# A change to a kernel

A Trainium2 kernel in Tile for eight cores. Each change is traced through the code before it is run; then its result is given, and at the end why.

## The inputs

From the reference program:

~~~python
kernel_name = 'mk_seq_postln_d1_jaxref_r8_49c300'
~~~

The reference program's inputs, by name, type and shape, before any split over the cores:

~~~text
L0_attn_x: bfloat16 [32, 256, 128]
L0_attn_wq: bfloat16 [128, 128]
L0_attn_wk: bfloat16 [128, 128]
L0_attn_wv: bfloat16 [128, 128]
L0_attn_wo: bfloat16 [128, 128]
L0_attn_bo: bfloat16 [128]
L0_ffn_w1_w: bfloat16 [512, 128]
L0_ffn_w1_s: bfloat16 [512]
L0_ffn_w2_w: bfloat16 [512, 128]
L0_ffn_w2_s: bfloat16 [512]
L0_ffn_h1_w: bfloat16 [512, 512]
L0_ffn_h1_s: bfloat16 [512]
L0_ffn_h2_w: bfloat16 [512, 512]
L0_ffn_h2_s: bfloat16 [512]
L0_ffn_w3_w: bfloat16 [128, 512]
L0_ffn_w3_s: bfloat16 [128]
~~~

## The kernel

This version passes the check below.

~~~python
import math
import numpy as np
import ml_dtypes
import concourse.bass as bass
import concourse.tile as tile
from concourse import mybir
from concourse.libnrt import ArmIdentity
from concourse.kernels.custom_comms.operand import get_peer_info
BF = mybir.dt.bfloat16
F32 = mybir.dt.float32
ALU = mybir.AluOpType
ACTF = mybir.ActivationFunctionType
ENG = mybir.EngineType
BRANCH = (ENG.PE, ENG.Activation, ENG.DVE, ENG.Pool, ENG.SP)
NB = 4
T = 256
H = 16
SHIFT = -10.0
DIAG = -14.0
EPS = 1e-5
REC_MIN, REC_MAX = 1e-33, 1e18
POOL_EMUL = (1, 3, 7)
POOL_EMUL_LAST = (1, 3, 5)
def input_shard_spec():
    return {"L0_attn_x": (("core_a", "core_b", "hbm"), None, None)}
def _bf(a):
    return np.asarray(a, np.float32).astype(ml_dtypes.bfloat16)
def _slopes():
    start = 2 ** (-2 ** (-(math.log2(H) - 3)))
    return np.array([start * start ** i for i in range(H)], np.float32).astype(np.float64)
def _split(v):
    hi = _bf(v).astype(np.float64)
    return hi, _bf(np.asarray(v, np.float64) - hi).astype(np.float64)
def _tables():
    s = _slopes()
    pos = np.arange(128)
    fq = np.zeros((128, 2, T))
    fk = np.zeros((128, T))
    for r in range(8):
        b = 16 * r + 8
        fk[b:b + 2, 128:] = pos
        fk[b + 2:b + 4, 128:] = 1
        fk[b + 4:b + 6, :128] = pos - 128
        fk[b + 6:b + 8, :128] = 1
        for g in range(2):
            sh = s[8 * g + r]
            hi, lo = _split(sh)
            fq[b, g, :128], fq[b + 1, g, :128] = -hi, -lo
            fq[b + 2, g, :128], fq[b + 3, g, :128] = _split(sh * (pos - 128) + SHIFT)
            fq[b + 4, g, 128:], fq[b + 5, g, 128:] = hi, lo
            fq[b + 6, g, 128:], fq[b + 7, g, 128:] = _split(-sh * pos + SHIFT)
            fq[b + 6, g, :128] = fq[b + 2, g, 128:] = DIAG
    dist = np.abs(pos[:, None] - pos[None, :])
    e = np.exp(SHIFT - DIAG - s[None, :, None] * dist[:, None, :])
    return _bf(np.concatenate([fk, fq.reshape(128, -1)], 1)), _bf(e.reshape(128, -1))
def kernel(tc, ins, outs):
    nc = tc.nc
    out = outs[0]
    feat_np, e_np = _tables()
    feat_d = nc.inline_tensor(feat_np, name="feat_c")
    e_d = nc.inline_tensor(e_np, name="e_c")
    x = ins["L0_attn_x"]
    with tc.sbuf_pool(name="const", bufs=1) as cp, \
         tc.sbuf_pool(name="work", bufs=1) as wp, \
         tc.psum_pool(name="ps", bufs=1) as pp:
        def mm():
            return pp.tile([128, 512], F32, name="mm", tag="mm", bufs=2)
        def mmb(tag="mm"):
            return pp.tile([128, 1024], BF, name="mmb" + tag, tag=tag, bufs=2)
        def big():
            return pp.tile([128, 2, 512], F32, name="s", tag="s", bufs=2)
        sched = {ENG.PE, ENG.Activation, ENG.DVE, ENG.Pool, ENG.SP}
        ident = cp.tile([128, 128], BF, name="ident")
        mask = cp.tile([128, 8], F32, name="mask")
        wqkvo = cp.tile([128, 4, 128], BF, name="wqkvo")
        xt = cp.tile([128, 8, 128], BF, name="xt")
        feat = cp.tile([128, 3 * T], BF, name="feat")
        ecst = cp.tile([128, H, 128], BF, name="ecst")
        w1T = cp.tile([128, 512], BF, name="w1T")
        w2T = cp.tile([128, 512], BF, name="w2T")
        h1T = cp.tile([128, 4, 512], BF, name="h1T")
        h2T = cp.tile([128, 4, 512], BF, name="h2T")
        h2F = cp.tile([128, 4, 512], BF, name="h2F")
        w3T = cp.tile([128, 4, 128], BF, name="w3T")
        w3n = cp.tile([128, 4, 128], BF, name="w3n")
        wqT = cp.tile([128, H, 16], BF, name="wqT")
        wkT = cp.tile([128, H, 16], BF, name="wkT")
        wvT = cp.tile([128, 128], BF, name="wvT")
        woT = cp.tile([128, 128], BF, name="woT")
        vaug = cp.tile([128, 8, H, 9], BF, name="vaug")
        zero2 = cp.tile([128, 2], F32, name="zero2")
        mhalf = cp.tile([128, 2], F32, name="mhalf")
        warm = cp.tile([128, 1], F32, name="warm")
        zeros = cp.tile([128, 512], BF, name="zeros")
        xb = cp.tile([128, 8, 128], F32, name="xb")
        xT = cp.tile([128, 1024], BF, name="xT")
        qs = cp.tile([128, NB, 2, T], BF, name="qs")
        ks = cp.tile([128, NB, 2, T], BF, name="ks")
        kblk = cp.tile([128, NB, 2, 8, T], BF, name="kblk")
        x1 = cp.tile([128, 8, 128], BF, name="x1")
        x1T = cp.tile([128, 1024], BF, name="x1T")
        y = [cp.tile([128, T], BF, name=f"y{b}") for b in range(NB)]
        every = [cp.tile([128, 8, T], BF, name=f"every{b}") for b in range(NB)]
        bo = cp.tile([128, 128], BF, name="bo")
        srow = {n: cp.tile([128, 512], BF, name=f"srow_{n}") for n in ("w1", "w2", "h2")}
        scol_raw = cp.tile([128, 2, 4], BF, name="scol_raw")
        scol = cp.tile([128, 2, 4], F32, name="scol")
        hA = [cp.tile([128, 4, T], BF, name=f"hA{b}") for b in range(NB)]
        hB = [cp.tile([128, 4, T], BF, name=f"hB{b}") for b in range(NB)]
        hC = [cp.tile([128, 4, T], BF, name=f"hC{b}") for b in range(NB)]
        s3 = cp.tile([128, 128], BF, name="s3")
        recs = cp.tile([128, NB, 2, H], F32, name="recs")
        okay = cp.tile([128, 128], BF, name="okay")
        ones = cp.tile([128, 1], BF, name="ones")
        count = cp.tile([1, 1], mybir.dt.int32, name="count")
        fq = feat[:, T:3 * T].rearrange("p (a c) -> p a c", a=2)
        fk = feat[:, 0:T]
        xr = x.rearrange("b (h p) d -> p (b h) d", p=128)
        er = e_d.rearrange("p (h c) -> p h c", h=H)
        def start():
            nc.sync.dma_start(out=xt[:, 0:2, :], in_=xr[:, 0:2, :])
            nc.scalar.dma_start(out=wqkvo[:, 1, :], in_=ins["L0_attn_wk"][:, :])
            nc.sync.dma_start(out=wqkvo[:, 0, :], in_=ins["L0_attn_wq"][:, :])
            nc.sync.dma_start(out=feat[:], in_=feat_d[:, :])
            nc.sync.dma_start(out=wqkvo[:, 2, :], in_=ins["L0_attn_wv"][:, :])
            nc.sync.dma_start(out=ecst[:, 0:8, :], in_=er[:, 0:8, :])
            nc.sync.dma_start(out=xt[:, 2:4, :], in_=xr[:, 2:4, :])
            nc.sync.dma_start(out=ecst[:, 8:16, :], in_=er[:, 8:16, :])
            nc.sync.dma_start(out=xt[:, 4:8, :], in_=xr[:, 4:8, :])
            nc.sync.dma_start(out=bo[:], in_=ins["L0_attn_bo"][None, :].broadcast_to([128, 128]))
            nc.sync.dma_start(out=wqkvo[:, 3, :], in_=ins["L0_attn_wo"][:, :])
            nc.vector.memset(zeros[:], 0.0)
            nc.vector.memset(warm[:], 0.0)
            nc.scalar.activation(out=warm[:], in_=warm[:], func=ACTF.Exp)
            nc.vector.memset(wkT[:], 0.0)
            nc.vector.memset(wqT[:], 0.0)
            nc.gpsimd.memset(ident[:], 0.0)
            nc.gpsimd.affine_select(out=ident[:], in_=ident[:], compare_op=ALU.not_equal, fill=1.0, base=0,
                                    pattern=[[-1, 128]], channel_multiplier=1)
            nc.gpsimd.memset(mask[:], 1.0)
            nc.gpsimd.affine_select(out=mask[:], in_=mask[:], compare_op=ALU.is_ge, fill=0.0, base=0,
                                    pattern=[[-16, 8]], channel_multiplier=1)
            nc.gpsimd.affine_select(out=mask[:], in_=mask[:], compare_op=ALU.is_ge, fill=0.0, base=15,
                                    pattern=[[16, 8]], channel_multiplier=-1)
            nc.vector.memset(kblk[:, 0, 1], 0.0)
            nc.gpsimd.memset(vaug[:, 0:2], 1.0)
            nc.gpsimd.memset(mhalf[:], -0.5)
            nc.gpsimd.memset(zero2[:], 0.0)
            nc.gpsimd.memset(ones[:], 1.0)
            nc.gpsimd.memset(kblk[:, 1].bitcast(F32), 0.0)
            nc.gpsimd.memset(vaug[:, 2:8], 1.0)
            nc.gpsimd.memset(kblk[:, 2].bitcast(F32), 0.0)
            nc.gpsimd.memset(kblk[:, 3].bitcast(F32), 0.0)
        scale_loads = [(t[:], ins[f"L0_ffn_{n}_s"][None, :].broadcast_to([128, 512])) for n, t in srow.items()]
        scale_loads += [(scol_raw[:, i, :], ins[f"L0_ffn_{n}_s"].rearrange("(m p) -> p m", p=128)) for i, n in enumerate(("h1", "h2"))]
        scale_loads += [(s3[:], ins["L0_ffn_w3_s"][None, :].broadcast_to([128, 128]))]
        scale_loads += [(w3n[:], ins["L0_ffn_w3_w"].rearrange("o (k c) -> o k c", k=4))]
        scale_loads = [scale_loads[i] for i in (0, 1, 3, 4, 2, 5, 6)]
        def scales(n, eng=None):
            for _ in range(n):
                o, i = scale_loads.pop(0)
                (nc.sync if eng is None else eng).dma_start(out=o, in_=i)
        def scale_prep():
            nc.gpsimd.tensor_copy(out=scol[:], in_=scol_raw[:])
        def xb_prep(b):
            nc.gpsimd.tensor_tensor(out=xb[:, 2 * b:2 * b + 2, :], in0=xt[:, 2 * b:2 * b + 2, :],
                                    in1=bo[:][:, None, :].broadcast_to([128, 2, 128]), op=ALU.add)
        def fold(t, s, out=None):
            nc.gpsimd.tensor_tensor(out=t if out is None else out, in0=t, in1=s, op=ALU.mult)
        wload = [(w1T[:], ins["L0_ffn_w1_w"][:, :]), (w2T[:], ins["L0_ffn_w2_w"][:, :])]
        wload += [(t[:, k, :], ins[f"L0_ffn_{n}_w"][:, k * 128:(k + 1) * 128]) for t, n in ((h1T, "h1"), (h2T, "h2")) for k in range(4)]
        wfold = [(w1T[:], srow["w1"][:]), (w2T[:], srow["w2"][:])]
        wfold += [(h2T[:, k, :], srow["h2"][:], h2F[:, k, :]) for k in range(4)]
        def weight_loads(n):
            for _ in range(min(n, len(wload))):
                o, i = wload.pop(0)
                nc.sync.dma_start(out=o, in_=i, transpose=True)
        def weight_folds(n):
            for _ in range(min(n, len(wfold))):
                fold(*wfold.pop(0))
        def load_xT(b0, b1, copy):
            p = mmb()
            n = 2 * (b1 - b0)
            for i in range(n):
                nc.tensor.transpose(p[:, i * 128:(i + 1) * 128], xt[:, 2 * b0 + i, :], ident[:])
            copy(xT[:, b0 * T:b1 * T], p[:, 0:n * 128])
        def proj(b, wT, g0, g1):
            p = mm()
            for g in range(g0, g1):
                nc.tensor.matmul(p[:, (g - g0) * T:(g - g0 + 1) * T], lhsT=wT[:, 8 * g:8 * g + 8, :].rearrange("p a c -> p (a c)"),
                                 rhs=xT[:, b * T:(b + 1) * T], start=True, stop=True)
            return p[:, 0:(g1 - g0) * T].rearrange("p (a c) -> p a c", a=g1 - g0)
        def q_proj(b, g0=0, g1=2):
            p = proj(b, wqT, g0, g1)
            nc.vector.tensor_tensor(out=qs[:, b, g0:g1, :], in0=p, in1=fq[:, g0:g1, :], op=ALU.add)
        def k_proj(b, g0=0, g1=2):
            p = proj(b, wkT, g0, g1)
            nc.vector.tensor_tensor(out=ks[:, b, g0:g1, :], in0=p, in1=fk[:, None, :].broadcast_to([128, g1 - g0, T]), op=ALU.add)
        def k_mask(eng, b, r, g0=0, g1=2):
            eng.tensor_scalar(out=kblk[:, b, g0:g1, r, :], in0=ks[:, b, g0:g1, :], scalar1=mask[:, r:r + 1], scalar2=None, op0=ALU.mult)
        def k_spread(b, g0=0, g1=2, r0=0):
            for r in range(r0, 8):
                nc.sync.dma_start(out=kblk[16 * r:16 * r + 16, b, g0:g1, r, :], in_=ks[16 * r:16 * r + 16, b, g0:g1, :])
        def v_proj(b):
            p = mm()
            for i in range(2):
                nc.tensor.matmul(p[:, i * 128:(i + 1) * 128], lhsT=xT[:, b * T + i * 128:b * T + (i + 1) * 128], rhs=wvT[:], start=True, stop=True)
            nc.vector.tensor_copy(out=vaug[:, 2 * b:2 * b + 2, :, 0:8], in_=p[:, 0:256].rearrange("p (t h d) -> p t h d", t=2, d=8))
        probs = {}
        avs = {}
        banks = {}
        def flip(b):
            return banks[b][:, 384:512].bitcast(BF)
        def scores(n):
            b, hp = divmod(n, 8)
            g, r0 = hp // 4, 2 * (hp % 4)
            s = big()
            for u in range(2):
                for jb in range(2):
                    nc.tensor.matmul(s[:, u, jb * T:(jb + 1) * T], lhsT=kblk[:, b, g, r0 + u, jb * 128:(jb + 1) * 128],
                                     rhs=qs[:, b, g, :], start=True, stop=True)
            p = wp.tile([128, 2, 4, 128], BF, name="p", tag="p", bufs=5)
            if n == 0:
                for u in range(2):
                    nc.scalar.activation(out=p[:, u].rearrange("p b c -> p (b c)"), in_=s[:, u, :], func=ACTF.Exp)
            else:
                nc.scalar.activation(out=p[:].rearrange("p a b c -> p (a b c)"), in_=s[:].rearrange("p a b -> p (a b)"), func=ACTF.Exp)
            probs[n] = p
        def emul(n):
            hp = n % 8
            d = probs[n][:, :, 0:4:3, :]
            if hp in (POOL_EMUL if n < 24 else POOL_EMUL_LAST):
                for u in range(2):
                    nc.gpsimd.tensor_tensor(out=d[:, u], in0=d[:, u], in1=ecst[:, 2 * hp + u, :][:, None, :].broadcast_to([128, 2, 128]), op=ALU.mult)
            else:
                nc.vector.tensor_tensor(out=d, in0=d, in1=ecst[:, 2 * hp:2 * hp + 2, :][:, :, None, :].broadcast_to([128, 2, 2, 128]), op=ALU.mult)
        def av(n):
            b, hp = divmod(n, 8)
            if hp == 0:
                banks[b] = pp.tile([128, 512], F32, name="av", tag="av", bufs=2)
                avs[b] = banks[b][:, 0:288].rearrange("p (i h d) -> p i h d", i=2, h=H)
            p = probs.pop(n)
            for u in range(2):
                h = 2 * hp + u
                for ib in range(2):
                    for jb in range(2):
                        nc.tensor.matmul(avs[b][:, ib, h, 0:9], lhsT=p[:, u, 2 * jb + ib, :], rhs=vaug[:, 2 * b + jb, h, :],
                                         start=(jb == 0), stop=(jb == 1))
        def layernorm_stats(r, n=2, neg=False):
            st = wp.tile([128, 2, 6], F32, name="st", tag="st", bufs=4)
            mv = wp.tile([128, 2, 2], F32, name="mv", tag="mv", bufs=4)
            ve = wp.tile([128, 2], F32, name="ve", tag="ve", bufs=4)
            rs = wp.tile([128, 2], F32, name="rs", tag="rs", bufs=4)
            for i in range(n):
                nc.vector.bn_stats(out=st[:, i, :], in_=r[:, i, :])
            for i in range(n):
                nc.vector.bn_aggr(out=mv[:, i, :], in_=st[:, i, :])
            nc.vector.tensor_scalar(out=ve[:, 0:n], in0=mv[:, 0:n, 1], scalar1=EPS, scalar2=None, op0=ALU.add)
            if neg:
                nm = wp.tile([128, 2], F32, name="nmean", tag="nmean", bufs=3)
                nc.gpsimd.tensor_tensor(out=nm[:], in0=zero2[:], in1=mv[:, :, 0], op=ALU.subtract)
            nc.gpsimd.tensor_tensor(out=rs[:, 0:n], in0=ve[:, 0:n], in1=mhalf[:, 0:n], op=ALU.pow)
            return (mv, rs, nm) if neg else (mv, rs)
        def layernorm_apply(r, mv, rs, dst):
            for i in range(len(dst)):
                nc.vector.tensor_scalar(out=dst[i], in0=r[:, i, :], scalar1=mv[:, i, 0:1], scalar2=rs[:, i:i + 1],
                                        op0=ALU.subtract, op1=ALU.mult)
        def layernorm_apply_act(r, mv, rs, negmean, dst, n=2):
            nm = wp.tile([128, 2], F32, name="nm", tag="nm", bufs=3)
            nc.gpsimd.tensor_tensor(out=nm[:], in0=negmean[:], in1=rs[:], op=ALU.mult)
            for i in range(n):
                nc.scalar.activation(out=dst[i], in_=r[:, i, :], func=ACTF.Identity, scale=rs[:, i:i + 1], bias=nm[:, i:i + 1])
        fin = {}
        def fin_norm(b):
            a = avs.pop(b)
            rec = recs[:, b]
            at = wp.tile([128, 2, H, 8], BF, name="at", tag="at", bufs=2)
            nc.vector.reciprocal(out=rec, in_=a[:, :, :, 8])
            nc.vector.tensor_tensor(out=at[:], in0=a[:, :, :, 0:8], in1=rec[:, :, :, None].broadcast_to([128, 2, H, 8]), op=ALU.mult)
            fin[b] = at
        def fin_transpose(b):
            at = fin.pop(b)
            pt = flip(b)
            for i in range(2):
                nc.tensor.transpose(pt[:, i * 128:(i + 1) * 128], at[:, i, :, :].rearrange("p h d -> p (h d)"), ident[:])
            atT = wp.tile([128, 256], BF, name="atT", tag="atT", bufs=2)
            nc.vector.tensor_copy(out=atT[:], in_=pt[:, 0:256])
            fin[b] = atT
        def fin_proj(b):
            atT = fin.pop(b)
            po = banks[b]
            for i in range(2):
                o = po[:, i * 128:(i + 1) * 128]
                nc.tensor.matmul(o, lhsT=atT[:, i * 128:(i + 1) * 128], rhs=woT[:], start=True, stop=True)
            fin[b] = po
        def fin_out(b):
            fin_proj(b)
            fin_stats(b)
        def fin_stats(b):
            po = fin.pop(b)
            r = wp.tile([128, 2, 128], F32, name="r", tag="r", bufs=2)
            nc.vector.tensor_tensor(out=r[:], in0=po[:, 0:256].rearrange("p (a c) -> p a c", a=2), in1=xb[:, 2 * b:2 * b + 2, :], op=ALU.add)
            fin[b] = (r, *layernorm_stats(r))
        def fin_apply(b):
            r, mv, rs = fin.pop(b)
            layernorm_apply(r, mv, rs, [x1[:, 2 * b + i, :] for i in range(2)])
        def fin_x1T(b, tag=None):
            p = mmb(tag) if tag else flip(b)
            for i in range(2):
                nc.tensor.transpose(p[:, i * 128:(i + 1) * 128], x1[:, 2 * b + i, :], ident[:])
            nc.vector.tensor_copy(out=x1T[:, b * T:(b + 1) * T].rearrange("p (i c) -> p i c", i=2), in_=p[:, 0:256].rearrange("p (c i) -> p i c", i=2))
        def glu_half(b, half, tag="mm"):
            xc = x1T[:, b * T:(b + 1) * T]
            t = wp.tile([128, 512], F32, name="gt", tag="gt", bufs=3)
            a = wp.tile([128, 512], F32, name="ga", tag="ga", bufs=2)
            u = []
            def mms(i, wT):
                if not u and tag == "s":
                    sb = big()
                    u.extend((sb[:, 0], sb[:, 1]))
                if len(u) == i:
                    u.append(pp.tile([128, 512], F32, name=f"u{tag}", tag=tag, bufs=2))
                for m in range(2):
                    mc = (2 * half + m) * 128
                    nc.tensor.matmul(u[i][:, m * T:(m + 1) * T], lhsT=wT[:, mc:mc + 128], rhs=xc, start=True, stop=True)
            def gate():
                mms(0, w1T)
                if tag == "s":
                    mms(1, w2T)
                nc.scalar.activation(out=t[:], in_=u[0][:, :], func=ACTF.Tanh, scale=0.5)
            def value():
                mms(1, w2T)
            def multiply():
                nc.vector.scalar_tensor_tensor(out=a[:], in0=t[:], scalar=1.0, in1=u[0][:, :], op0=ALU.add, op1=ALU.mult)
            def finish():
                nc.vector.scalar_tensor_tensor(out=hA[b][:, 2 * half:2 * half + 2, :].rearrange("p a c -> p (a c)"), in0=u[1][:, :], scalar=0.5,
                                               in1=a[:], op0=ALU.mult, op1=ALU.mult)
            return gate, value, lambda: (multiply(), finish()), multiply, finish
        def glu_now(b, half, tag="mm"):
            for f in glu_half(b, half, tag)[0:3]:
                f()
        def chunks(*banks):
            return [u[:, i * T:(i + 1) * T] for u in banks for i in range(2)]
        def big_chunks():
            u = big()
            return chunks(u[:, 0], u[:, 1])
        layers = {(0, False): (hA, hB, h1T, scol[:, 0, :]), (1, False): (hB, hC, h2T, scol[:, 1, :]), (1, True): (hB, hC, h2F, None)}
        def dense(b, layer, between={}):
            dense_act(b, layer, dense_mm(b, layer, big_chunks(), between))
        def dense_act(b, layer, u):
            _, dst, _, scale = layers[layer, False]
            for m in range(4):
                nc.scalar.activation(out=dst[b][:, m, :], in_=u[m], func=ACTF.Gelu, scale=scale[:, m:m + 1])
        def dense_mm(b, layer, u, between={}, ms=range(4), ks=range(4)):
            src, _, wT, _ = layers[layer, False]
            for m in ms:
                for k in ks:
                    nc.tensor.matmul(u[m], lhsT=wT[:, k, m * 128:(m + 1) * 128], rhs=src[b][:, k, :], start=(k == 0), stop=(k == 3))
                for f in between.get(m, ()):
                    f()
            return u
        def dense_pair(b, layer, c):
            src, dst, wT, scale = layers[layer, False]
            u = pp.tile([128, 512], F32, name="ud", tag="av", bufs=2)
            for i in range(2):
                m = 2 * c + i
                for k in range(4):
                    nc.tensor.matmul(u[:, i * T:(i + 1) * T], lhsT=wT[:, k, m * 128:(m + 1) * 128], rhs=src[b][:, k, :], start=(k == 0), stop=(k == 3))
                nc.scalar.activation(out=dst[b][:, m, :], in_=u[:, i * T:(i + 1) * T], func=ACTF.Gelu, scale=scale[:, m:m + 1])
        def dense_part(b, layer, c, tag, half=None):
            src, dst, wT, scale = layers[layer, True]
            u = big()[:, 0] if tag == "s" else pp.tile([128, 512], F32, name=f"u{tag}", tag=tag, bufs=2)
            ms = range(4) if half is None else range(2 * half, 2 * half + 2)
            for j, m in enumerate(ms):
                for k in range(4):
                    nc.tensor.matmul(u[:, j * 128:(j + 1) * 128], lhsT=wT[:, k, m * 128:(m + 1) * 128],
                                     rhs=src[b][:, k, c * 128:(c + 1) * 128], start=(k == 0), stop=(k == 3))
            nc.scalar.activation(out=dst[b][:, ms[0]:ms[-1] + 1, c * 128:(c + 1) * 128],
                                 in_=u[:, 0:128 * len(ms)].rearrange("p (m c) -> p m c", c=128), func=ACTF.Gelu)
        def last(b, part=(0, 1), tag="av"):
            h = hC[b]
            u = big()[:, 0] if tag == "s" else pp.tile([128, 512], F32, name="ul" + tag, tag=tag, bufs=2)
            n = len(part)
            for c, i in enumerate(part):
                o = u[:, c * 128:(c + 1) * 128]
                nc.tensor.matmul(o, lhsT=x1T[:, b * T + i * 128:b * T + (i + 1) * 128], rhs=ident[:], start=True, stop=False)
                for k in range(4):
                    nc.tensor.matmul(o, lhsT=h[:, k, i * 128:(i + 1) * 128], rhs=w3T[:, k, :], start=False, stop=(k == 3))
            r = u[:, 0:n * 128].rearrange("p (a c) -> p a c", a=n)
            dst = [y[b][:, i * 128:(i + 1) * 128] for i in part]
            if b == NB - 1:
                st = layernorm_stats(r, n)
                return lambda: layernorm_apply(r, *st, dst)
            st = layernorm_stats(r, n, True)
            return lambda: layernorm_apply_act(r, *st, dst)
        def range_test(b0, b1):
            f = recs[:, b0:b1].rearrange("p b i h -> p (b i h)")
            n = 32 * (b1 - b0)
            t = wp.tile([128, n], F32, name=f"tst{b0}")
            nc.vector.tensor_scalar(out=t[:], in0=f, scalar1=REC_MIN, scalar2=None, op0=ALU.is_ge)
            nc.vector.scalar_tensor_tensor(out=okay[:, 32 * b0:32 * b1], in0=f, scalar=REC_MAX, in1=t[:], op0=ALU.is_le, op1=ALU.mult)
        def range_count(tag):
            c = pp.tile([128, 512], F32, name="cnt", tag=tag, bufs=2)
            nc.tensor.matmul(c[0:1, 0:128], lhsT=ones[:], rhs=okay[:], start=True, stop=True)
            nc.vector.tensor_reduce(out=count[:], in_=c[0:1, 0:128], op=ALU.min, axis=mybir.AxisListType.X)
        def safe_attention():
            dist = wp.tile([128, 128], F32, name="dist")
            slope = wp.tile([128, H], F32, name="slope")
            nc.gpsimd.iota(dist[:], pattern=[[1, 128]], base=0, channel_multiplier=-1, allow_small_or_imprecise_dtypes=True)
            nc.vector.scalar_tensor_tensor(out=dist[:], in0=dist[:], scalar=-1.0, in1=dist[:], op0=ALU.mult, op1=ALU.max)
            for h, v in enumerate(_slopes()):
                nc.gpsimd.memset(slope[:, h:h + 1], -float(v))
            s = big()[:, 0]
            t = mmb("av")
            a = pp.tile([128, 2, H, 16], F32, name="av", tag="av", bufs=2)
            with tc.For_i(0, NB) as b:
                sel = bass.ds(b, 1)
                for g in range(2):
                    with tc.For_i(0, 8) as r:
                        bias = wp.tile([128, 128], F32, name="bias")
                        z = wp.tile([128, 4, 128], F32, name="z")
                        m = wp.tile([128, 2], F32, name="m")
                        p = wp.tile([128, 4, 128], BF, name="pn")
                        pT = wp.tile([128, 2, 2, 128], BF, name="pT")
                        for ib in range(2):
                            nc.tensor.matmul(s[:, ib * T:(ib + 1) * T], lhsT=qs[:, sel, g, ib * 128:(ib + 1) * 128].rearrange("p a c -> p (a c)"),
                                             rhs=kblk[:, sel, g, bass.ds(r, 1), :].rearrange("p a b c -> p (a b c)"), start=True, stop=True)
                        s4 = s.rearrange("p (a c) -> p a c", c=128)
                        z2 = z[:].rearrange("p (a c) d -> p a (c d)", a=2)
                        nc.vector.tensor_scalar(out=bias[:], in0=dist[:], scalar1=slope[:, bass.ds(8 * g + r, 1)], scalar2=SHIFT - DIAG,
                                                op0=ALU.mult, op1=ALU.add)
                        nc.vector.tensor_tensor(out=z[:, 0:4:3, :], in0=s4[:, 0:4:3, :], in1=bias[:][:, None, :].broadcast_to([128, 2, 128]), op=ALU.add)
                        nc.vector.tensor_copy(out=z[:, 1:3, :], in_=s4[:, 1:3, :])
                        nc.vector.tensor_reduce(out=m[:], in_=z2, op=ALU.max, axis=mybir.AxisListType.X)
                        nc.vector.tensor_tensor(out=z2, in0=z2, in1=m[:][:, :, None].broadcast_to([128, 2, T]), op=ALU.subtract)
                        nc.scalar.activation(out=p[:], in_=z[:], func=ACTF.Exp)
                        for ib in range(2):
                            for jb in range(2):
                                nc.tensor.transpose(t[:, (2 * jb + ib) * 128:(2 * jb + ib + 1) * 128], p[:, 2 * ib + jb, :], ident[:])
                        nc.vector.tensor_copy(out=pT[:].rearrange("p a b c -> p (a b c)"), in_=t[:, 0:512])
                        for ib in range(2):
                            for jb in range(2):
                                nc.tensor.matmul(a[:, ib, bass.ds(8 * g + r, 1), 0:9].rearrange("p a c -> p (a c)"), lhsT=pT[:, jb, ib, :],
                                                 rhs=vaug[:, bass.ds(2 * b + jb, 1), bass.ds(8 * g + r, 1), :].rearrange("p a b c -> p (a b c)"),
                                                 start=(jb == 0), stop=(jb == 1))
                rec = wp.tile([128, 2, H], F32, name="rec")
                at = wp.tile([128, 2, H, 8], BF, name="at", tag="at", bufs=2)
                nc.vector.reciprocal(out=rec[:], in_=a[:, :, :, 8])
                nc.vector.tensor_tensor(out=at[:], in0=a[:, :, :, 0:8], in1=rec[:][:, :, :, None].broadcast_to([128, 2, H, 8]), op=ALU.mult)
                for i in range(2):
                    nc.tensor.transpose(t[:, i * 128:(i + 1) * 128], at[:, i, :, :].rearrange("p h d -> p (h d)"), ident[:])
                atT = wp.tile([128, 256], BF, name="atT", tag="atT", bufs=2)
                nc.vector.tensor_copy(out=atT[:], in_=t[:, 0:256])
                for i in range(2):
                    nc.tensor.matmul(s[:, i * 128:(i + 1) * 128], lhsT=atT[:, i * 128:(i + 1) * 128], rhs=woT[:], start=True, stop=True)
                res = wp.tile([128, 2, 128], F32, name="r", tag="r", bufs=2)
                nc.vector.tensor_tensor(out=res[:], in0=s[:, 0:256].rearrange("p (a c) -> p a c", a=2), in1=xb[:, bass.ds(2 * b, 2), :], op=ALU.add)
                x1b = wp.tile([128, 2, 128], BF, name="x1b")
                layernorm_apply(res, *layernorm_stats(res), [x1b[:, i, :] for i in range(2)])
                nc.vector.tensor_copy(out=x1[:, bass.ds(2 * b, 2), :], in_=x1b[:])
                for i in range(2):
                    nc.tensor.transpose(t[:, i * 128:(i + 1) * 128], x1b[:, i, :], ident[:])
                nc.vector.tensor_copy(out=x1T[:, bass.ds(b * T, T)].rearrange("p (i c) -> p i c", i=2), in_=t[:, 0:256].rearrange("p (c i) -> p i c", i=2))
        arms = [ArmIdentity(k, n=256) for k in range(256)]
        home = {(a.node_id_4, a.logical): a for a in arms}
        outr = out.rearrange("(r b) (p i) d -> b p r (i d)", r=8, i=2)
        def route(arm, rank):
            base = arm.logical - arm.logical % 8
            src = home[(arm.node_id_4, base + rank)]
            return get_peer_info(src.pa, home[(arm.node_id_4, base)].pa)
        def send(cc, b):
            for arm in tc.SwitchCoreId([ENG.Pool, ENG.SP], n=256):
                rank = arm.logical % 8
                if rank:
                    to = route(arm, rank)
                    cc.remote_dma(every[b][:, rank, :], y[b][:], remote_sem=cc.sems[b], pid=to.peer_pid,
                                  routing_id=to.peer_routing_id, dma_engine_mask=to.peer_dma_mask)
                else:
                    nc.sync.dma_start(out=outr[b, :, 0, :], in_=y[b][:])
                    total = sum(route(arm, r).peer_dma_mask.bit_count() for r in range(1, 8))
                    cc.wait_inc(cc.sems[b], total, acquire=[every[b][:]])
                    nc.sync.dma_start(out=outr[b, :, 1:8, :], in_=every[b][:, 1:8, :])
        with tc.manual_schedule(engines=sched):
            start()
            def warmup(n):
                d = big()
                for _ in range(n):
                    nc.tensor.matmul(d[:, 0, :], lhsT=zeros[:, 0:128], rhs=zeros[:], start=True, stop=True)
            def pair(w):
                return w[:, 0:8, :].rearrange("p a c -> p (a c)"), w[:, 8:16, :].rearrange("p a c -> p (a c)")
            warmup(5)
            load_xT(0, 1, lambda o, i: nc.scalar.copy(out=o, in_=i))
            pw = mmb()
            nc.tensor.transpose(pw[:, 0:128], wqkvo[:, 1, :], ident[:])
            nc.tensor.transpose(pw[:, 128:256], wqkvo[:, 0, :], ident[:])
            nc.vector.tensor_copy(out=wkT[:, :, 0:8], in_=pw[:, 0:128].rearrange("p (h d) -> p h d", d=8))
            nc.vector.tensor_scalar(out=wqT[:, :, 0:8], in0=pw[:, 128:256].rearrange("p (h d) -> p h d", d=8),
                                    scalar1=1.0 / math.sqrt(8.0), scalar2=None, op0=ALU.mult)
            warmup(1)
            k_proj(0, 0, 1)
            pq = mm()
            nc.tensor.matmul(pq[:, 0:T], lhsT=pair(wqT)[0], rhs=xT[:, 0:T], start=True, stop=False)
            nc.tensor.matmul(pq[:, 0:T], lhsT=ident[:], rhs=fq[:, 0, :], start=False, stop=True)
            nc.scalar.copy(out=qs[:, 0, 0, :], in_=pq[:, 0:T])
            scales(2, nc.scalar)
            for r in range(2):
                k_mask(nc.vector, 0, r, 0, 1)
            warmup(1)
            k_proj(0, 1, 2)
            k_spread(0, 1, 2, 2)
            scores(0)
            for r in range(2, 6):
                k_mask(nc.vector, 0, r, 0, 1)
            pv = mmb()
            nc.tensor.transpose(pv[:, 0:128], wqkvo[:, 2, :], ident[:])
            nc.vector.tensor_copy(out=wvT[:], in_=pv[:, 0:128])
            scores(1)
            for r in range(6, 8):
                k_mask(nc.vector, 0, r, 0, 1)
            load_xT(1, 2, lambda o, i: nc.vector.tensor_copy(out=o, in_=i))
            v_proj(0)
            q_proj(0, 1, 2)
            for r in range(2):
                k_mask(nc.vector, 0, r, 1, 2)
            emul(0)
            slots = {n: [] for n in range(8 * NB)}
            def at(n, *fs):
                slots[n].extend(fs)
            late = {n: [] for n in range(8 * NB)}
            vcopy = lambda o, i: nc.vector.tensor_copy(out=o, in_=i)
            def wo_prep():
                po = mmb()
                nc.tensor.transpose(po[:, 0:128], wqkvo[:, 3, :], ident[:])
                nc.vector.tensor_copy(out=woT[:], in_=po[:, 0:128])
            def w3_prep():
                p3 = mmb()
                for k in range(4):
                    nc.tensor.transpose(p3[:, k * 128:(k + 1) * 128], w3n[:, k, :], ident[:])
                nc.vector.tensor_tensor(out=w3T[:], in0=p3[:, 0:512].rearrange("p (k c) -> p k c", k=4),
                                        in1=s3[:][:, None, :].broadcast_to([128, 4, 128]), op=ALU.mult)
            at(2, lambda: k_proj(1, 0, 1))
            at(3, lambda: k_proj(1, 1, 2), lambda: k_spread(1), lambda: weight_loads(3))
            at(4, lambda: q_proj(1, 0, 1))
            at(5, lambda: q_proj(1, 1, 2))
            at(6, lambda: v_proj(1))
            at(7, lambda: load_xT(2, 3, vcopy))
            for b, n, n2 in ((1, 8, 8), (2, 16, 13)):
                at(n2, lambda b=b: k_proj(b + 1, 0, 1))
                at(n2 + 1, lambda b=b: k_proj(b + 1, 1, 2), lambda b=b: k_spread(b + 1), lambda b=b: (scales(2), weight_loads(3)) if b == 1 else (weight_loads(99), scales(3)))
                at(n2 + 2, lambda b=b: q_proj(b + 1, 0, 1))
                at(n2 + 3, lambda b=b: q_proj(b + 1, 1, 2))
                at(n2 + 4, lambda b=b: v_proj(b + 1))
                at(n + 2, lambda b=b: fin_norm(b - 1))
                late[n + 4].append(lambda b=b: fin_transpose(b - 1))
                late[n + 5].append(lambda b=b: fin_out(b - 1))
                at(n + 8, lambda b=b: fin_apply(b - 1))
                late[n + 9].append(lambda b=b: fin_x1T(b - 1))
            at(10, wo_prep)
            at(11, lambda: load_xT(3, 4, vcopy))
            g00, g01, g10, g11 = glu_half(0, 0), glu_half(0, 1), glu_half(1, 0), glu_half(1, 1)
            early = {n: [] for n in range(8 * NB)}
            for n, g in ((19, g00), (21, g01), (28, g10), (30, g11)):
                at(n, g[0])
                at(n + 1, g[1])
                late[n + 1].append(g[2])
            d10, d10_tile = [], []
            u10 = wp.tile([128, 512], F32, name="u10")
            def d10_mm(ms, ks):
                if not d10:
                    d10_tile.append(mm())
                    d10.extend(chunks(d10_tile[0]) + [None, None])
                if ms[0] == 2 and d10[2] is None:
                    d10[2:] = chunks(big()[:, 0])
                dense_mm(0, 0, d10, ms=ms, ks=ks)
            def d10_copy():
                nc.vector.tensor_copy(out=u10[:], in_=d10_tile[0][:])
                d10[0:2] = chunks(u10)
            for n, m, ks_ in ((24, 0, (0, 1)), (25, 0, (2, 3)), (26, 1, (0, 1)), (27, 1, (2, 3))):
                at(n, lambda m=m, ks_=ks_: d10_mm((m,), ks_))
            late[27].append(d10_copy)
            at(26, lambda: fin_norm(2))
            late[28].append(lambda: fin_transpose(2))
            late[29].append(lambda: fin_out(2))
            late[31].append(lambda: fin_apply(2))
            late[5].append(lambda: xb_prep(0))
            late[12] += [lambda: xb_prep(1)]
            late[12] += [lambda: weight_folds(1)]
            late[14] += [lambda: weight_folds(1)]
            late[20] += [scale_prep]
            late[22] += [lambda: xb_prep(2)]
            late[30] += [lambda: xb_prep(3)]
            for n in range(2, 8 * NB):
                for f in early[n]:
                    f()
                scores(n)
                if n >= 3:
                    av(n - 3)
                for f in slots[n]:
                    f()
                emul(n - 1)
                for f in late[n]:
                    f()
            emul(31)
            d10_mm((2, 3), range(4))
            av(29)
            av(30)
            g20, g21, g30, g31 = glu_half(2, 0), glu_half(2, 1, "av"), glu_half(3, 0), glu_half(3, 1, "av")
            u1 = dense_mm(1, 0, big_chunks(), {1: [lambda: av(31), lambda: fin_norm(3), lambda: fin_x1T(2)]})
            dense_act(0, 0, d10)
            g20[0]()
            g20[1]()
            fin_transpose(3)
            dense_act(1, 0, u1)
            range_test(0, 4)
            fin_proj(3)
            range_count("av")
            fin_stats(3)
            u = big_chunks()
            dense_mm(0, 1, u)
            g20[3]()
            fin_apply(3)
            with tc.collective(replica_groups=[list(range(8))], shared_outs=[e[:] for e in every], sems=NB) as cc:
                cc.wait_entry_barrier(synchronizes=[])
                good = nc.values_load(count[0:1, 0:1], engines=BRANCH, skip_runtime_bounds_check_because="it is only compared with 128")
                with tc.If(good < 128, preferred_fallthrough_block=False):
                    safe_attention()
                    for b in range(2):
                        glu_now(b, 0, "av")
                        glu_now(b, 1, "av")
                    for m in range(2):
                        dense_pair(0, 0, m)
                    for m in range(2):
                        dense_pair(1, 0, m)
                    dense_mm(0, 1, u)
                    g20[0]()
                    g20[1]()
                    g20[3]()
                dense_act(0, 1, u)
                g20[4]()
                g21[0]()
                g21[1]()
                dense(1, 1, {0: [lambda: fin_x1T(3, "mm")], 1: [g21[2]], 3: [*g30[0:3], *g31[0:2], g31[3]]})
                weight_folds(99)
                dense(2, 0, {2: [w3_prep, g31[4]]})
                ln0 = last(0, (0, 1), "mm")
                ln0()
                ln1 = last(1)
                send(cc, 0)
                dense(3, 0)
                dense_part(2, 1, 0, "mm")
                dense_part(2, 1, 1, "mm")
                ln1()
                send(cc, 1)
                dense_part(3, 1, 0, "s", 0)
                ln2 = last(2)
                dense_part(3, 1, 0, "s", 1)
                dense_part(3, 1, 1, "mm", 0)
                dense_part(3, 1, 1, "mm", 1)
                ln2()
                send(cc, 2)
                ln3a = last(3, (0,), "s")
                ln3b = last(3, (1,), "av")
                ln3a()
                ln3b()
                send(cc, 3)
~~~

## The check

Each version is built for the chip and then run in the instruction-level simulator with its race detector on. The run must end, and the outputs must be finite and agree with the reference within bounds. A version can fail by a data race, a semaphore race, a deadlock, NaN or inf, wrong values, a read of memory that it has not written, or a refusal by the build. The simulator fills memory that was never written with NaN and refuses most reads of bytes that still belong to an earlier tile. Tile gives a tile its slot at its first write; tiles of one tag take their slots in the order in which the code first writes them, while other ready work may be reordered; a deadlock over slots is found when the kernel is built.

## Change 1, to the kernel above

~~~diff
--- before.py
+++ after.py
@@ -325,8 +325,6 @@
                     nc.tensor.matmul(u[i][:, m * T:(m + 1) * T], lhsT=wT[:, mc:mc + 128], rhs=xc, start=True, stop=True)
             def gate():
                 mms(0, w1T)
-                if tag == "s":
-                    mms(1, w2T)
                 nc.scalar.activation(out=t[:], in_=u[0][:, :], func=ACTF.Tanh, scale=0.5)
             def value():
                 mms(1, w2T)
@@ -552,17 +550,17 @@
                 at(n2 + 4, lambda b=b: v_proj(b + 1))
                 at(n + 2, lambda b=b: fin_norm(b - 1))
                 late[n + 4].append(lambda b=b: fin_transpose(b - 1))
-                late[n + 5].append(lambda b=b: fin_out(b - 1))
-                at(n + 8, lambda b=b: fin_apply(b - 1))
-                late[n + 9].append(lambda b=b: fin_x1T(b - 1))
+                late[n + (5 if b == 1 else 7)].append(lambda b=b: fin_out(b - 1))
+                at(n + (8 if b == 1 else 10), lambda b=b: fin_apply(b - 1))
+                late[n + (9 if b == 1 else 11)].append(lambda b=b: fin_x1T(b - 1))
             at(10, wo_prep)
             at(11, lambda: load_xT(3, 4, vcopy))
             g00, g01, g10, g11 = glu_half(0, 0), glu_half(0, 1), glu_half(1, 0), glu_half(1, 1)
             early = {n: [] for n in range(8 * NB)}
             for n, g in ((19, g00), (21, g01), (28, g10), (30, g11)):
-                at(n, g[0])
-                at(n + 1, g[1])
-                late[n + 1].append(g[2])
+                early[n].append(g[0])
+                at(n, g[1])
+                at(n + 1, g[2])
             d10, d10_tile = [], []
             u10 = wp.tile([128, 512], F32, name="u10")
             def d10_mm(ms, ks):
@@ -579,9 +577,7 @@
                 at(n, lambda m=m, ks_=ks_: d10_mm((m,), ks_))
             late[27].append(d10_copy)
             at(26, lambda: fin_norm(2))
-            late[28].append(lambda: fin_transpose(2))
-            late[29].append(lambda: fin_out(2))
-            late[31].append(lambda: fin_apply(2))
+            late[29].append(lambda: fin_transpose(2))
             late[5].append(lambda: xb_prep(0))
             late[12] += [lambda: xb_prep(1)]
             late[12] += [lambda: weight_folds(1)]
@@ -601,20 +597,22 @@
                 for f in late[n]:
                     f()
             emul(31)
+            fin_proj(2)
+            av(29)
             d10_mm((2, 3), range(4))
-            av(29)
             av(30)
+            fin_stats(2)
             g20, g21, g30, g31 = glu_half(2, 0), glu_half(2, 1, "av"), glu_half(3, 0), glu_half(3, 1, "av")
-            u1 = dense_mm(1, 0, big_chunks(), {1: [lambda: av(31), lambda: fin_norm(3), lambda: fin_x1T(2)]})
+            u1 = dense_mm(1, 0, big_chunks(), {0: [lambda: av(31), lambda: fin_norm(3), lambda: fin_apply(2)], 1: [lambda: fin_transpose(3)]})
+            fin_x1T(2)
             dense_act(0, 0, d10)
+            range_test(0, 4)
+            fin_proj(3)
+            fin_stats(3)
+            dense_act(1, 0, u1)
+            range_count("av")
             g20[0]()
             g20[1]()
-            fin_transpose(3)
-            dense_act(1, 0, u1)
-            range_test(0, 4)
-            fin_proj(3)
-            range_count("av")
-            fin_stats(3)
             u = big_chunks()
             dense_mm(0, 1, u)
             g20[3]()
~~~

### Trace

1. The hunks, in the diff's order.
 - `gate()` loses its `tag == "s"` branch (tag "s", `u[1]`).
 - For b=2, `fin_out(1)` moves from late[21] to late[23], `fin_apply(1)` from 24 to 26, and `fin_x1T(1)` from late[25] to late[27]. For b=1 the numbers stay. These touch `banks[1]` (tag "av"), `x1` and `x1T`.
 - The GLU gates move to `early[n]`, the values to slot n and the finishes to slot n+1 (tag "mm", `hA`).
 - `fin_transpose(2)` moves from late[28] to late[29]. `fin_out(2)` and `fin_apply(2)` leave the loop (`banks[2]`, `r`).
 - The tail now has `fin_proj(2)`, `av(29)`, `d10_mm`, `av(30)`, `fin_stats(2)`, new `between` lists, and `g20` after `range_count("av")`.

2. `gate()`: is any live `glu_half` made with tag "s"? The calls use the default "mm" or "av", and `glu_now` in the fallback passes "av". The removed branch is never taken, so its removal changes nothing.

3. Tag "mm" (2 slots) under the new GLU positions. At n=19, `early[19]` runs `mms(0, w1T)` (one slot) and slot 19 runs `mms(1, w2T)` (the other). Slot 20 runs multiply and finish. The earlier user is `v_proj(3)` at slot 17, already copied out. `g01` does the same at 21, 21 and 22. `d10_mm` takes one slot at 24, and `d10_copy` in late[27] reads it out. `g10` takes two at 28 and finishes at slot 29; `g11` takes two at 30 and finishes at slot 31. No "mm" allocation needs a tile whose last reader comes later in the code.

4. GLU data. `g00` reads `x1T` of batch 0, written in late[17], before early[19]. `g10` at early[28] reads batch 1, written by `fin_x1T(1)` in late[27], which is one loop position earlier in the code. `d10` at 24 reads `hA[0]`, whose halves are finished at slots 20 and 22. These dependencies close.

5. The dictionary `fin` for batch 1: `fin_norm(1)` at slot 18, `fin_transpose(1)` in late[20], `fin_out(1)` in late[23], `fin_apply(1)` at slot 26, `fin_x1T(1)` in late[27]. The pop sequence is at, atT, po, (r, mv, rs), so types match. `xb_prep(1)` ran in late[12].

6. Tag "av": two slots, `bufs=2`. `banks[b] = pp.tile([128, 512], F32, name="av", tag="av", bufs=2)` runs in `av(n)` when hp is 0, and `av(n - 3)` is called at loop position n.
 - `av(0)` at n=3: `banks[0]` takes slot A.
 - `av(8)` at n=11: `banks[1]` takes slot B.
 - `av(16)` at n=19: `banks[2]` needs A. The last access to `banks[0]` is `fin_x1T(0)` through `flip(0)` in late[17]. It is free.
 - `av(24)` at n=27: `banks[3]` needs a slot. `banks[2]` in A is still to receive `fin_norm(2)`'s successors, with `fin_transpose(2)` only in late[29]. So it must be B.

7. Is B free at n=27? `fin_x1T(b)` without a tag uses `p = mmb(tag) if tag else flip(b)`, that is `banks[1][:, 384:512]`. For b=2 its position is now 16+11=27, in `late`. The loop body at n=27 is `early`, `scores(27)`, `av(24)`, `slots[27]`, `emul(26)`, `late[27]`. Hence the first write of `banks[3]` stands before the last writes (two transposes) and the last read (`nc.vector.tensor_copy(out=x1T...`) of `banks[1]`. Previously late[25] ended that use two positions earlier.

8. Does that close a cycle? The `av(24)` matmul on PE waits for the release of `banks[1]`. That release depends on all its accessors, including the transposes of `fin_x1T(1)`, which are also PE instructions and stand later. Under `tc.manual_schedule(engines=sched)`, with PE in `sched`, the name indicates that PE keeps the written order. Then the transposes sit behind the matmul that waits for them. MATMULs also start and complete in program order by the Trainium skill's TensorE page, so the chip will not lift the transposes ahead.

9. Could the builder move the transposes ahead? They depend only on `x1` of batch 1 from slot 26 and on `ident`, not on `av(24)`; a scheduler free to reorder ready PE work would escape. What `manual_schedule` does with a blocked head is not printed. The printed code releases every other old tile by an earlier line: `d10_copy` empties the "mm" tile just before `g10`, and `fin_x1T(2)` precedes `range_count("av")`. This fits order-keeping engines without proving it.

10. The tail: `fin_norm(2)` at 26 follows `av(23)`. `fin_transpose(2)` in late[29] yields atT, `fin_proj(2)` yields po, `fin_stats(2)` reads `xb` batch 2 (late[22]), and `fin_apply(2)` runs in the between list of m=0. `fin_x1T(2)` comes after `dense_mm` and before `range_count("av")`, so A is freed in time for `cnt`. `av(31)` precedes `fin_norm(3)`, then `fin_transpose(3)` and `fin_proj(3)`.

11. Tag "s" in the tail: `d10`'s second half takes one, `u1` the other. `dense_act(0, 0, d10)` precedes `u = big_chunks()`, and `dense_act(1, 0, u1)` precedes the next. `fin_stats` of 2 and 3 use `r` with two buffers, batch 1's `r` having been consumed at 26. `g20` reads `x1T` of batch 2 after `fin_x1T(2)`. No fault here.

12. PSUM bits inside `banks[2]`: the transposes write columns 384:512 and `fin_proj` columns 0:256, after `fin_norm(2)` has read 0:288. Each projection is a single start/stop matmul, so no open accumulation is cut.

13. Weighing: one fault stands, the "av" slot cycle at n=27. `banks[3]` waits for `banks[1]`, whose last transposes are behind it on PE. It would be found as the kernel is built. Only a scheduler that moves `fin_x1T(1)` ahead would avoid it. The forecast is a deadlock over slots.

Verdict before the run: it deadlocks (chance of passing: 21 in 100).

### Result

The version deadlocked.

~~~text
concourse.bass_interp.DeadlockException: Deadlock detected!
Tile av_876 (needed by I-877, InstMatmult from kernel.py::247) is waiting for a slot of tag 'av' (without tag= or offset=, a tile's tag is its name) of pool 'ps' (bufs=2); all of that tag's slots are held by av_491, av_698.
If the tiles on a line above must be live at the same time, raise bufs= for their tag or give some of them another tag.
Core 0, ins I-878, InstMatmult from kernel.py::247 deadlocked waiting for instruction I-877, InstMatmult from kernel.py::247 to start in instruction I-878
Core 0, ins I-879, InstMatmult from kernel.py::247 deadlocked waiting for instruction I-878, InstMatmult from kernel.py::247 to start in instruction I-879
Core 0, ins I-883, InstMatmult from kernel.py::247 deadlocked waiting for instruction I-882, InstMatmult from kernels/tile_own_1
~~~

## Trying a fix

Steps 6 to 8 found it: waiting av_876 is `banks[3]`, first written by I-877 at line 247; holders av_491 and av_698 are likely `banks[1]` and `banks[2]`. The message's tail is cut. The repair tried here ends `fin_x1T(1)` before `av(24)`, yet after `fin_apply(1)`.

~~~diff
--- before.py
+++ after.py
@@ -553,5 +553,5 @@
                 late[n + (5 if b == 1 else 7)].append(lambda b=b: fin_out(b - 1))
                 at(n + (8 if b == 1 else 10), lambda b=b: fin_apply(b - 1))
-                late[n + (9 if b == 1 else 11)].append(lambda b=b: fin_x1T(b - 1))
+                late[n + (9 if b == 1 else 10)].append(lambda b=b: fin_x1T(b - 1))
             at(10, wo_prep)
             at(11, lambda: load_xT(3, 4, vcopy))
~~~

`fin_x1T(1)` now runs in late[26], after `fin_apply(1)` in slot 26 and before `av(24)` at 27, so `banks[1]` is released by earlier lines. `g10` at 28 still finds its `x1T`. `fin_x1T(2)` ends the use of `banks[2]` before `cnt`, and the "mm" and "s" tiles also close. The remaining risk is a hidden fault in the reordered tail or the fallback. Chance of passing: 88 in 100.

The patched version passed the check.

The run confirms that one changed number removes the deadlock and that no second fault follows in the check; the patched version was not run on a chip. The patch cures the fault. It gives up one loop position of the delay to `fin_x1T(1)` and keeps the rest. `early[27]`, ahead of `av(24)`, would likewise close the order, but was not run.

## Why change 1 failed

The rule is that of the check: a tile takes its slot at its first write, and a reused slot must first be released by every access to its old tile. An engine that keeps the written order cannot reach a release that stands behind the waiting instruction. Before the change `late[25]` protected these lines, since it ended the use of `banks[1]` before position 27.

On a chip. The build stops while the instructions are being ordered, so no program exists and nothing reaches a chip.

The trace in hindsight. The forecast was right, and steps 6 to 8 decided it. Step 9's open doubt, whether the ready transposes could be moved ahead, is settled for this build: the message shows matmuls queued behind the waiting one, and the build found no way round. That step rested on a guess about `manual_schedule`, whose code is not printed, and said so. The pass of the patched version bears out that steps 10 to 12 found no fault in the tail.

To carry over. When a change delays a finishing step that still writes or reads a rotating tile, compare its loop position, and its place within the loop body, with the first write of the tile `bufs` allocations later. A cycle arises where the finishing step stands behind that write on the same in-order engine, or waits for an instruction that does, while all the other slots of that tag stay held too.
